# A change to a kernel

A Trainium2 kernel in raw Bass. Each change is traced through the code before it is run; then its result is given, and at the end why.

## The inputs

From the reference program:

~~~python
kernel_name = 'mk_conv_attn_hybrid_d2_conv_nchw256_r2_5fb6e2'
~~~

The reference program's inputs, by name, type and shape:

~~~text
x: float32 [8, 128, 32, 32]
L0_conv_bn_gamma: float32 [128]
L0_conv_bn_beta: float32 [128]
L0_conv_bn_mean: float32 [128]
L0_conv_bn_var: float32 [128]
L0_conv_dw_w: float32 [128]
L0_conv_pw_w: float32 [384, 128]
L0_conv_out_w: float32 [128, 128]
L0_conv_out_b: float32 [128]
L1_attn_w_qkv: float32 [384, 128]
L1_attn_w_proj: float32 [128, 128]
L1_attn_qn_w: float32 [2]
L1_attn_kn_w: float32 [2]
L1_ffn_Wr: float32 [128, 8]
L1_ffn_br: float32 [8]
L1_ffn_W1: float32 [8, 128, 128]
L1_ffn_b1: float32 [8, 128]
L1_ffn_g1: float32 [8, 128]
L1_ffn_be1: float32 [8, 128]
L1_ffn_m1: float32 [8, 128]
L1_ffn_v1: float32 [8, 128]
L1_ffn_W2: float32 [8, 128, 128]
L1_ffn_b2: float32 [8, 128]
L1_ffn_g2: float32 [8, 128]
L1_ffn_be2: float32 [8, 128]
L1_ffn_m2: float32 [8, 128]
L1_ffn_v2: float32 [8, 128]
L1_ffn_Wo: float32 [8, 128, 128]
L1_ffn_bo: float32 [8, 128]
~~~

## The kernel

This version passes the check below. Parts that the changes do not touch are left out, as marked.

~~~python
from contextlib import ExitStack
import concourse.bass as bass
from concourse import mybir
F32 = mybir.dt.float32
BF16 = mybir.dt.bfloat16
I32 = mybir.dt.int32
ACT = mybir.ActivationFunctionType
ALU = mybir.AluOpType
AX_X = mybir.AxisListType.X
ds = bass.ds
P = 128
B = 8
H = W = 32
T = H * W
HALF = T // 2
NT = T // P
# ... lines 17 to 20 left out
NE = 8
HG = 4
# ... lines 23 to 31 left out
INC = 16
QS = 256
# ... lines 34 to 36 left out
GK = W
# ... lines 38 to 59 left out
HIGH_FIRST = min(q for q, units in enumerate(QUADS) if any(t >= NT // 2 for _, t in units))
LOW_LAST = max(q for q, units in enumerate(QUADS) if any(t < NT // 2 for _, t in units))
BPC = 3
NC = NQ * HG // BPC
CW = BPC * HALF
PRING = 8
RQ = PRING * BPC // HG
VW = 3 * NH1 + P // HG
HR = P // HG
# ... lines 69 to 74 left out
            out.append([s, j, t, 1])
    return out
GPI = NH1 // HG
MISC = (5, 9)
C_AT = {(0, 0): "m0", (0, 1): "m1", (1, 0): "q0", (1, 1): "q1", (2, 0): "k0", (2, 1): "k1", (3, 0): "vb",
# ... lines 80 to 94 stand in the diff
    if (gi, slot) in C_AT and n + 1 < B:
        return "C", n + 1, C_AT[gi, slot]
    if (gi, slot) in Z_AT and n + 2 < B:
        return "Z", n + 2, Z_AT[gi, slot]
    if (gi, slot) in E_AT and n > 0:
        return "E", n - 1, E_AT[gi, slot]
# ... lines 101 to 103 left out
def last_chunk(q):
    return (HG * q + HG - 1) // BPC
# ... lines 106 to 110 left out
def hybrid_kernel(nc, a, out):
# ... lines 112 to 118 left out
    with ExitStack() as ctx:
        def sb(name, shape, dt=F32):
            return ctx.enter_context(nc.sbuf_tensor(name, shape, dt))
        def sem(name):
            return ctx.enter_context(nc.semaphore(name))
        X = sb("X", [P, B, T])
        WT = sb("WT", [P, 8 * P])
        ident = sb("ident", [P, P])
        mean_w = sb("mean_w", [P, P])
        causal = sb("causal", [P, P])
        PT = sb("PT", [P, NPR])
# ... lines 130 to 141 stand in the diff
                self.at = at
            def __call__(self, shape, dt=F32):
                n = 1
                for s in shape:
                    n *= s
# ... lines 147 to 150 left out
                assert self.at <= arena_bytes, self.at
# ... lines 152 to 159 left out
        cut = Cut()
        WR = cut([8, P])
# ... lines 162 to 164 left out
        cut = Cut(NT * NH0 * QS * 4)
        parts[0:2] = [cut([6, T], BF16) for _ in range(2)]
        rest0 = [cut([T]) for _ in range(2)]
        cut = Cut()
        E0 = [cut([NT, NH0, QS]) for _ in range(2)]
# ... lines 170 to 173 left out
        sums = cut([QS])
# ... lines 175 to 177 left out
        maxima = cut([2, NH0, GK], BF16)
        spread = cut([NT, P], BF16)
        window = cut([2 * GK - RB])
        identb = cut([P], BF16)
        cut = Cut()
# ... lines 183 to 186 left out
        cut = Cut(24 * 1024)
        PR1 = cut([PRING * CW])
        in_v = cut.at
        V1 = [cut([NT, VW]) for _ in range(2)]
# ... lines 191 to 194 left out
        spare = cut([HALF])
        dv, dev, dtmp = [cut([NT]) for _ in range(3)]
        sq_h, xc_h, xn_h = [[t[:, th * HALF:(th + 1) * HALF] for th in range(2)] for t in (sq, xc, xn)]
        Oe = [cut([T]) for _ in range(2)]
        expand = cut([2, P])
# ... lines 200 to 207 stand in the diff
        xn0 = cut([T])
        nrm0_4, spare0 = [cut([HALF]) for _ in range(2)]
        planes0 = cut([15, HALF], BF16)
        cut = Cut(104 * 1024)
        nrm0 = [cut([HALF]) for _ in range(4)] + [nrm0_4]
        dev0 = cut([NT])
        xc0_h, sq0_h, xn0_h = [[t[:, th * HALF:(th + 1) * HALF] for th in range(2)] for t in (xc0, sq0, xn0)]
        rst0 = (sq0_h[0], sq0_h[1], xc0_h[0], xc0_h[1], xn0_h[1])
        cut = Cut(24 * 1024)
# ... lines 217 to 220 left out
        cut = Cut()
        h2_first = [cut([HALF]) for _ in range(11)]
        cut = Cut(in_v)
        h2_first += [cut([HALF]) for _ in range(5)]
        cut = Cut(in_c)
        W1, W2, Wo = [cut([NE, P]) for _ in range(3)]
        cut = Cut(in_c_late)
        h2w = [cut([HALF]) for _ in range(2)]
        res = [cut([HALF]) for _ in range(2)]
        lg = cut([NT, NE])
        lw = cut([NT, NE])
        lm = cut([NT])
        ps = ctx.enter_context(nc.psum_tensor("ps", [P, 8 * HALF], F32))
        def bank(k, n=1):
            return ps[:, k * HALF:(k + n) * HALF]
# ... lines 236 to 249 left out
        w_loaded, ffn_w_loaded = sem("w_loaded"), sem("ffn_w_loaded")
        x_loaded_first, x_loaded_rest = sem("x_loaded_first"), sem("x_loaded_rest")
        ident_set, eps_set = sem("ident_set"), sem("eps_set")
# ... lines 253 to 272 left out
        e_pe, e_dve, e_pool = [sem(n) for n in ("e_pe", "e_dve", "e_pool")]
# ... lines 274 to 279 left out
        f_mm, f_dve, f_exp, f_set = [sem(n) for n in ("f_mm", "f_dve", "f_exp", "f_set")]
# ... lines 281 to 318 left out
        class Steps:
            def __init__(self, s, names):
                self.s, self.names = s, names
            def after(self, eng, i, name):
                wait(eng, self.s, i * len(self.names) + self.names.index(name) + 1)
# ... lines 324 to 326 left out
        C0P = Steps(c0_pe, ["z0", "z1", "m0", "m1", "q0", "q1", "vb", "k0", "k1", "va", "v0", "v1"])
        C0D = Steps(c0_dve, ["x0", "x1", "xc0", "xc1", "eb", "vq", "vk", "rr0", "rr1", "n0", "n1", "n2", "n3",
                             "p0", "p1", "own", "bound", "guard"] + named(["rst"], five) + ["dev"])
        C0A = Steps(c0_act, ["sq0", "sq1", "r0", "s0", "r1", "s1", "s2", "s3", "rsd0", "rsd1", "sd", "ab0", "ab1"]
                    + named(["hi", "mid"], five) + ["val0", "val1"])
        C0G = Steps(c0_pool, ["ss0", "ss1"] + named(["lo"], five))
        ZP = Steps(z_pe, ["z0", "z1"])
        ZD = Steps(z_dve, ["x0", "x1"])
        CP = Steps(c_pe, list(C_AT.values()))
        CD = Steps(c_dve, ["xc0", "xc1", "r0", "r1", "r2", "r3", "eb", "qv", "qy0"] + rounds("q", "aby", [1])
                   + ["dv0", "dv1", "dy0"] + rounds("q", "aby", [2, 3]) + ["val0", "n0", "n1", "val1", "kv", "ky0"]
                   + rounds("k", "aby", [1, 2, 3]) + ["n2", "n3", "ab0", "ab1", "ab", "bound"]
                   + named(["hi", "rst"], range(4)) + ["guard", "hi4", "rst4"] + named(["mid", "lo"], five))
# ... lines 340 to 346 stand in the diff
                C0G.after(eng, 0, "lo4")
            else:
                CD.after(eng, n - 1, "lo4")
        def hi_plane(k):
            return 3 * k
# ... lines 352 to 355 left out
        def rows(dram, n, r, k):
# ... lines 357 to 359 left out
        def _(sp):
# ... lines 361 to 363 left out
            sp.dma_start(WR[:, 4:7, :], a["L1_attn_w_qkv"].rearrange("(k p) c -> p k c", p=P)).then_inc(w_loaded, INC)
            sp.dma_start(WR[:, 7, :], a["L1_attn_w_proj"]).then_inc(w_loaded, INC)
            for k, name in enumerate(["L1_attn_qn_w", "L1_attn_kn_w"]):
                sp.dma_start(qkw[:, 2 * k:2 * k + 2],
                             a[name].rearrange("(o c) -> o c", o=1).to_broadcast([P, 2])).then_inc(w_loaded, INC)
# ... lines 369 to 375 stand in the diff
                sp.dma_start(parts0[b].rearrange("k p t -> p k t"), parts[b % 3]).then_inc(a_stored[b % 3], INC)
            def load_k(b, par):
                for tile, kinds in ((K1, (3, 4, 3)), (K2, (5, 3, 4))):
                    for r, kind in enumerate(kinds):
                        src = parts0[ds(b, 1), kind].rearrange("o (n i) t -> i (o n) t", n=NH0)
# ... lines 381 to 387 left out
            def load_v(b, par):
                sp.dma_start(V0[par], Yall[:, ds(b, 1), :].rearrange("p o t -> p (o t)")).then_inc(v_loaded[par], INC)
            def feed(i, last=False):
                for st in range(2 * STEPS):
                    g = i * (2 * STEPS) + st
                    for r, part_made in enumerate((b_rhi, b_rmid, b_rlo)):
                        sp.wait_ge(part_made, g + 1)
                        for n in range(NH0):
                            sp.dma_start(RS[st % 2][GK * r:GK * (r + 1), n, :], rec_parts[GK * n:GK * (n + 1), r, :])\
# ... lines 397 to 424 left out
            def store_stacks(n):
                for d in range(2):
# ... lines 427 to 431 left out
                    sp.dma_start(rows(qstack, n, r + 5, 1), planes[:, q + 2:q + 3, :]).then_inc(c_stored, INC)
                    sp.dma_start(rows(kstack, n, r, 3), planes[:, k:k + 3, :]).then_inc(c_stored, INC)
                    sp.dma_start(rows(kstack, n, r + 3, 2), planes[:, k:k + 2, :]).then_inc(c_stored, INC)
                    sp.dma_start(rows(kstack, n, r + 5, 1), planes[:, k:k + 1, :]).then_inc(c_stored, INC)
                last_lo(sp, n)
                g = hi_plane(4)
                sp.dma_start(rows(qstack, n, STACK, 3), planes[:, g:g + 3, :]).then_inc(c_stored, INC)
            def load_group(g, par):
                n, gi = g // GPI, g % GPI
# ... lines 441 to 446 left out
            def store_group(g, par):
                sp.wait_ge(d_ev, g * 2 + 2)
                for j in range(HG):
                    sp.dma_start(attn1[g * HG + j], Oe[par][HR * j:HR * j + 3, :]).then_inc(d_stored[par], INC)
            def load_attended(n):
                for par in range(2):
                    sp.wait_ge(d_stored[par], (n + 1) * GPI // 2 * HG * INC)
# ... lines 454 to 461 left out
            for what, first, count in (("hi", 0, 3), ("mid", 3, 2)):
                for d in range(2):
                    C0A.after(sp, 0, f"{what}{d}")
                    plane = hi_plane(d) + (what == "mid")
                    sp.dma_start(rows(qstack, 0, 6 * d + first, count),
                                 planes0[:, plane:plane + 1, :].to_broadcast([P, count, HALF])).then_inc(c_stored, INC)
            for d in range(2):
                q, k = hi_plane(d), hi_plane(2 + d)
                C0G.after(sp, 0, f"lo{d}")
                sp.dma_start(rows(qstack, 0, 6 * d + 5, 1), planes0[:, q + 2:q + 3, :]).then_inc(c_stored, INC)
                C0G.after(sp, 0, f"lo{2 + d}")
                sp.dma_start(rows(kstack, 0, 6 * d, 3), planes0[:, k:k + 3, :]).then_inc(c_stored, INC)
            g = hi_plane(4)
            C0G.after(sp, 0, "lo4")
            sp.dma_start(rows(qstack, 0, STACK, 3), planes0[:, g:g + 3, :]).then_inc(c_stored, INC)
# ... lines 477 to 480 left out
            for g in range(NG):
                n, gi = g // GPI, g % GPI
                if g + 2 < NG:
                    if gi == GPI - 2:
# ... lines 485 to 487 left out
                if n > 0 and gi == 0:
                    load_attended(n - 1)
                if n == B - 1 and gi == 3:
                    for w, name in ((W1, "L1_ffn_W1"), (W2, "L1_ffn_W2"), (Wo, "L1_ffn_Wo")):
                        sp.dma_start(w, a[name].rearrange("e d h -> d e h")).then_inc(ffn_w_loaded, INC)
                store_group(g, g % 2)
                if n + 1 < B and gi == 11:
# ... lines 495 to 500 left out
            for e in range(NE):
                sp.dma_start(wB[:, e, :], gate[e:e + 1, :].to_broadcast([P, T])).then_inc(f_wb[e], INC)
# ... lines 503 to 510 left out
        def _(pool):
            pool.memset(ident[:, :], 0.0).then_inc(ident_set, 1)
            pool.memset(causal[:, :], BIG).then_inc(ident_set, 1)
            pool.memset(mean_w[:, :], 1.0 / P).then_inc(eps_set, 1)
            pool.memset(eps_c[:, 0:1], LN_EPS).then_inc(eps_set, 1)
            pool.memset(eps_c[:, 1:2], RMS_EPS).then_inc(eps_set, 1)
            pool.memset(eps_c[:, 2:3], 0.0).then_inc(eps_set, 1)
            pool.wait_ge(ident_set, 2)
            pool.affine_select(out=ident[:, :], in_=ident[:, :], compare_op=ALU.not_equal, fill=1.0, base=0,
# ... lines 520 to 530 stand in the diff
                made[0] += 1
                ins.then_inc(b_const, 1)
                pool.wait_ge(b_const, made[0])
            constant(pool.tensor_copy(identb, ident[:, :]))
            constant(pool.memset(spread[0:3 * GK], 0.0))
            constant(pool.memset(window, 0.0))
            for par in range(2):
                constant(pool.memset(K2[par][3 * GK:P], 0.0))
            for r in range(3):
                v = flat(spread[GK * r:GK * (r + 1)]).rearrange("p (y x) -> p y x", x=GK)
                constant(pool.affine_select(out=v, in_=v, compare_op=ALU.not_equal, fill=1.0, base=0,
                                            pattern=[[-1, H], [0, GK]], channel_multiplier=1))
            for j in range(RB):
                at = GK - RB + j
                constant(pool.memset(window[GK * j:GK * (j + 1), at:at + 1], 1.0))
            pool.wait_ge(a_bn, 1)
            for par in range(2):
                v = K2[par][3 * GK:P].rearrange("p n (y x) -> p n y x", x=GK)
                constant(pool.affine_select(out=v, in_=v, compare_op=ALU.not_equal, fill=-1.0, base=0,
                                            pattern=[[0, NH0], [-1, H], [0, GK]], channel_multiplier=1))
# ... lines 551 to 565 left out
            def pool_c0():
                def squares(k):
                    C0A.after(pool, 0, f"s{2 * k + 1}")
                    pool.tensor_tensor(xn0_h[k], xn0_h[k], spare0, ALU.add).then_inc(c0_pool, 1)
# ... lines 570 to 589 left out
                for par in range(2):
                    e_v = expand[:, par, :].rearrange("p (h d) -> p h d", d=2)
                    pool.affine_select(out=e_v, in_=e_v, compare_op=ALU.not_equal, fill=1.0, base=-NH1 * par,
                                       pattern=[[-1, NH1], [0, 2]], channel_multiplier=1).then_inc(e_set, 1)
            pool_c0()
            def pool_root(steps, n, p, t_sem, first, v, y, t):
                first()
                for j in (1, 2, 3):
                    if j > 1:
                        steps.after(pool, n, f"{p}y{j - 1}")
                    pool.tensor_tensor(t, y, y, ALU.mult).then_inc(t_sem, 1)
                    steps.after(pool, n, f"{p}a{j}")
                    pool.tensor_tensor(t, t, v, ALU.mult).then_inc(t_sem, 1)
                    steps.after(pool, n, f"{p}b{j}")
                    pool.tensor_scalar(t, t, -0.5, 1.5, ALU.mult, ALU.add).then_inc(t_sem, 1)
                    steps.after(pool, n, f"{p}c{j}")
                    pool.tensor_tensor(y, y, t, ALU.mult).then_inc(t_sem, 1)
            def low_copied(g):
                pool.wait_ge(d_ev, g * 2 + 1)
            def pool_c(n):
# ... lines 610 to 615 left out
                for j, last in enumerate(("ssq", "ssk")):
# ... lines 617 to 621 left out
                    pool.tensor_tensor(xn_h[j], xn_h[j], scratch[j], ALU.add).then_inc(c_pool, 1)
# ... lines 623 to 628 left out
                pool.tensor_tensor(spare, spare, xn_h[1], ALU.add).then_inc(c_pool, 1)
            def pool_e(n):
                if n + 1 < B:
                    low_copied((n + 1) * GPI + 12)
                for th in range(2):
                    ED.after(pool, n, f"xc{th}")
                    v = num[:, th * HALF:(th + 1) * HALF]
                    pool.tensor_tensor(esq[:, th * HALF:(th + 1) * HALF], v, v, ALU.mult).then_inc(e_pool, 1)
# ... lines 637 to 645 left out
        def _(act):
# ... lines 647 to 663 left out
            for b in range(B):
# ... lines 665 to 670 left out
                act.activation(V0[b] if b < 2 else Yall[:, b, :], bank(4, 2), ACT.Copy).then_inc(a_hi, 1)
# ... lines 672 to 716 left out
            def act_c0(k):
# ... lines 718 to 734 left out
                elif k == 9:
# ... lines 736 to 739 left out
                    act.activation(dev0, bank(2)[:, 0:NT], ACT.Sqrt, bias=eps_c[:, 0:1]).then_inc(c0_act, 1)
# ... lines 741 to 758 left out
                elif k == 14:
# ... lines 760 to 765 left out
                    for d in range(2):
                        kk = hi_plane(2 + d)
                        act.dma_start(rows(kstack, 0, 6 * d + 3, 2), planes0[:, kk:kk + 2, :]).then_inc(c_stored, INC)
                        act.dma_start(rows(kstack, 0, 6 * d + 5, 1), planes0[:, kk:kk + 1, :]).then_inc(c_stored, INC)
            turns(act, act_b, act_c0)
            act.activation(eps_c[:, 4:5], eps_c[:, 2:3], ACT.Exp)
            for f in range(NG * NC):
                act.wait_ge(d_qk, f + 1)
                wait(act, d_pv, (BPC * f + BPC - 1 - RQ * HG) // HG + 1)
                at = f % PRING * CW
                act.activation(PR1[:, at:at + CW], bank(BPC * (f % 2), BPC), ACT.Exp).then_inc(d_exp, 1)
            def relu1(i, k):
# ... lines 778 to 780 left out
                act.activation(h1[k % 2], bank(k % 2), ACT.Relu, bias=cv(c_B1 + e), scale=cv(c_A1 + e)).then_inc(g_r1, 1)
            def relu2(i, k, to):
                n, e = i * (2 * NE) + k, k % NE
                act.wait_ge(g_h2, n + 1)
                act.activation(to, bank(2 + k % 2), ACT.Relu, bias=cv(c_B2 + e), scale=cv(c_A2 + e)).then_inc(g_r2, 1)
            for k in range(2 * NE):
                if k == 2 * NE - 1:
                    act.wait_ge(f_dve, 3)
                    act.activation(lw, lg, ACT.Exp).then_inc(f_exp, 1)
# ... lines 790 to 804 left out
        def _(pe):
            pe.wait_ge(ident_set, 4)
            pe.wait_ge(w_loaded, W_LOADS * INC)
            for k in range(8):
                mm = pe.transpose(ps[:, k * P:(k + 1) * P], WR[:, k, :], ident[:, :])
            mm.then_inc(w_turned, 1)
            pe.transpose(bank(2)[:, 0:NPR], PRr[0:NPR, :], ident[0:NPR, 0:NPR]).then_inc(w_turned, 1)
            pe.wait_ge(w_copied, 4)
            def pe_a(i):
                for par in range(2):
                    b = i * 2 + par
                    pe.wait_ge(a_bn, b + 1)
                    for k, w in enumerate(("q0", "k0")):
                        wait(pe, a_rest, b * 2 + (k - 1))
                        for th in range(2):
                            mm = pe.matmul(bank(2 * k + th), wt(w), half(xbn[par], th), start=True, stop=True)
                        mm.then_inc(a_mm, 1)
                    wait(pe, a_hi, b * 5 - 2)
                    for t in range(NT):
                        mm = pe.matmul(bank(4, 2)[:, t * P:(t + 1) * P], xbn[par][:, t * P:(t + 1) * P], wt("v0"),
                                       start=True, stop=True)
                    mm.then_inc(a_mm, 1)
# ... lines 827 to 830 left out
            def sums_of(i, k, K):
                if in_range(i, k, L_SUM):
# ... lines 833 to 837 left out
                    for n in range(NH0):
                        mm = pe.matmul(bank(7)[GK * n:GK * (n + 1), 0:QS],
                                       window[:, GK - RB - RB * kb:2 * GK - RB - RB * kb], E0[sl][:, kb, n, :],
                                       start=kb == 0, stop=kb == SUB - 1, skip_group_check=True)
                    mm.then_inc(b_sum, 1)
            def pe_b(i, subs):
                for k in subs:
                    K = i * TURN + k
                    if k % NH0 == 0 and in_range(i, k, L_MOVE):
# ... lines 847 to 849 left out
                        for n in range(NH0):
                            mm = pe.matmul(bank(2)[3 * GK:P, n * P:(n + 1) * P],
                                           maxima[:, (k - L_MOVE) // NH0 % 2, n, :], identb, start=True, stop=True)
                        mm.then_inc(b_moved, 1)
                    if in_range(i, k, 0):
# ... lines 855 to 862 left out
                        for r, keys in enumerate((K1, K2)):
                            mm = pe.matmul(bank(r), Q1[q // 2][D0 * r:D0 * (r + 1), n + r, at:at + P],
                                           half(keys[par][D0 * r:D0 * (r + 1), n + r, :], th), start=True, stop=True)
                        mm.then_inc(b_raw, 1)
                    if k % NH0 == 0:
                        sums_of(i, k, K)
                    for hp in range(2):
                        if in_range(i, k, L_EXP):
# ... lines 871 to 878 left out
                            for n in (2 * hp, 2 * hp + 1):
# ... lines 880 to 882 left out
                                mm = pe.matmul(o, K2[par][:, n, kb * P:(kb + 1) * P],
                                               Q2[q // 2][:, n, at:at + QS], start=False, stop=True)
                            mm.then_inc(b_qk, 1)
                        if in_range(i, k, L_NORM):
# ... lines 887 to 890 left out
                            pe.matmul(bank(4 + hp), spread[0:3 * GK, c % SUB, :],
                                      RS[c // SUB % 2][0:3 * GK, 2 * hp:2 * hp + 2, :].rearrange("p n q -> p (n q)"),
# ... lines 893 to 895 left out
                    if in_range(i, k, L_PV):
# ... lines 897 to 903 left out
                        for n in range(NH0):
                            v = kb * P + D0 * n
                            mm = pe.matmul(bank(6)[D0 * n:D0 * (n + 1), 0:QS], V0[par][:, v:v + D0], E0[sl][:, kb, n, :],
                                           start=kb == 0, stop=kb == SUB - 1, skip_group_check=True)
                        mm.then_inc(b_pv, 1)
            def columns(ap, th):
                return ap[:, th * HALF:(th + 1) * HALF]
            def variance(squares, blocks, o, t_sem):
                for t in blocks:
                    mm = pe.matmul(o[:, t:t + 1], squares[:, t * P:(t + 1) * P], mean_w[:, 0:1], start=True, stop=True)
                mm.then_inc(t_sem, 1)
            def variance_by_head(squares, o, t_sem):
                for th in range(2):
                    mm = pe.matmul(o[NH1 * th:NH1 * (th + 1), :], mean_w[:, 0:NH1], columns(squares, th),
                                   start=True, stop=True)
                mm.then_inc(t_sem, 1)
            def project(n, th, o, t_sem):
# ... lines 921 to 931 stand in the diff
                                   columns(centred, th),
                                   start=True, stop=True)
                mm.then_inc(t_sem, 1)
            def values_of(centred, th, o, t_sem):
                for t in range(NT // 2):
                    at = th * HALF + t * P
                    mm = pe.matmul(o[:, t * P:(t + 1) * P], centred[:, at:at + P], wt("v1"), start=True, stop=True)
                mm.then_inc(t_sem, 1)
            def pe_c0(k):
# ... lines 941 to 948 left out
                elif k == 3:
                    C0D.after(pe, 0, "xc1")
                    for j in range(2):
                        queries_keys(xc0, j, bank(j), c0_pe)
# ... lines 953 to 955 left out
                elif k == 7:
                    C0D.after(pe, 0, "eb")
                    C0A.after(pe, 0, "s1")
                    for j in range(2):
                        queries_keys(xc0, 2 + j, bank(j), c0_pe)
                elif k == 9:
                    pe.wait_ge(b_exp, 2 * SUB * NSTEP)
                    variance(sq0, range(NT), bank(2), c0_pe)
                elif k == 12:
                    values_of(xc0, 0, bank(3), c0_pe)
                    C0A.after(pe, 0, "sd")
                    values_of(xc0, 1, bank(2), c0_pe)
# ... lines 968 to 974 left out
            def pe_c(n, name, o):
                m = n - 1
                if name in ("m0", "m1"):
# ... lines 978 to 980 left out
                elif name in ("q0", "q1", "k0", "k1"):
                    CD.after(pe, m, "xc1")
# ... lines 983 to 986 left out
                elif name in ("va0", "va1"):
                    th = int(name[2])
                    CG.after(pe, m, "sq1")
                    variance(sq, range(th * NT // 2, (th + 1) * NT // 2), o, c_pe)
                else:
                    CD.after(pe, m, "xc1")
                    values_of(xc, int(name[1]), o, c_pe)
            def pe_e(n, name, o):
                th = int(name[-1]) if name[-1] in "01" else 0
                if name in ("y0", "y1"):
                    ED.after(pe, n, "rd")
                    pe.matmul(o, expand[:, th, :], den, start=True, stop=True).then_inc(e_pe, 1)
                elif name in ("z0", "z1"):
                    ED.after(pe, n, f"y{th}")
                    pe.matmul(o, wt("proj"), columns(num, th), start=True, stop=True).then_inc(e_pe, 1)
                elif name in ("m0", "m1"):
                    ED.after(pe, n, f"x{th}")
                    mean_of(n, th, o, e_pe)
# ... lines 1005 to 1025 stand in the diff
                g, c = f // NC, f % NC
                par = g % 2
                if c == 0:
                    pe.wait_ge(d_loaded[par], (g // 2 + 1) * D_LOADS * INC)
                wait(pe, d_exp, f - 1)
                at = BPC * (f % 2)
                banks = [(k % BPC, k // HG, k % HG) for k in range(BPC * c, BPC * c + BPC)]
                for r in range(max(len(runs(QUADS[q])) for _, q, _ in banks)):
                    for k, q, h in banks:
                        if r < len(runs(QUADS[q])):
                            s, j, t, n = runs(QUADS[q])[r]
                            mm = pe.matmul(bank(at + k)[:, s * P:(s + n) * P],
                                           Ks[par][HR * h:HR * h + QROWS, j * P:(j + 1) * P],
                                           Qs[par][HR * h:HR * h + QROWS, t * P:(t + n) * P], start=True, stop=True)
                mm.then_inc(d_qk, 1)
            def read_out(what):
# ... lines 1042 to 1046 left out
                else:
                    ED.after(pe, n, E_READ[name])
# ... lines 1049 to 1053 left out
            def values1(g, q):
                n, gi = g // GPI, g % GPI
# ... lines 1056 to 1059 left out
                if q == 0:
                    if gi == 0 and n:
# ... lines 1062 to 1072 left out
                for s, j, t, k in runs(QUADS[q]):
# ... lines 1074 to 1076 left out
                    for h in range(HG):
                        v = 3 * (gi * HG + h)
                        mm = pe.matmul(o[HR * h:HR * (h + 1), :], V1[n % 2][:, j, v:v + HR],
# ... lines 1080 to 1082 left out
                mm.then_inc(d_pv, 1)
# ... lines 1084 to 1115 left out
            pe.wait_ge(ffn_w_loaded, FFN_LOADS * INC)
# ... lines 1117 to 1125 left out
            for name in TAIL_ORDER:
# ... lines 1127 to 1132 left out
                elif name == "tr":
                    pe.wait_ge(f_dve, 6)
                    for t in range(NT):
                        mm = pe.transpose(bank(6, 2)[0:NE, t * P:(t + 1) * P], lw[:, t, :], ident[:, :])
                    mm.then_inc(f_mm, 1)
                elif name == "bias":
                    pe.wait_ge(f_dve, 7)
                    for th in range(2):
                        mm = pe.matmul(bank(4 + th), bo[:, :], wT[0:NE, th * HALF:(th + 1) * HALF], start=True, stop=True)
                    mm.then_inc(f_mm, 1)
# ... lines 1143 to 1169 left out
        def _(dve):
# ... lines 1171 to 1173 left out
            dve.tensor_scalar(cv(c_sd, NE), param("L1_ffn_v1"), BN_EPS, None, ALU.add).then_inc(param_step, 1)
# ... lines 1175 to 1190 left out
            def normalized(b):
                wait(dve, a_mm, b * 3 - 3)
                dve.tensor_scalar(xbn[b % 2], X[:, b, :], cv(c_scale0), cv(c_bias0),
                                  ALU.mult, ALU.add).then_inc(a_bn, 1)
# ... lines 1195 to 1209 left out
            def dve_b(i, subs):
                for k in subs:
                    K = i * TURN + k
                    if in_range(i, k, 0):
# ... lines 1214 to 1216 left out
                        dve.reduce_max(maxima[:, k // NH0 % 2, n:n + 2, y:y + H // 2],
                                       bank(0, 2).rearrange("p (n y x) -> p n y x", n=2, x=GK), AX_X).then_inc(b_max, 1)
# ... lines 1219 to 1234 left out
            def columns(ap, th):
                return ap[:, th * HALF:(th + 1) * HALF]
            def residual(n, th, o, t_sem):
                x = columns(X[:, n, :], th)
                dve.scalar_tensor_tensor(x, o, param("L0_conv_out_b"), x, ALU.add, ALU.add).then_inc(t_sem, 1)
            def dve_c0(k):
# ... lines 1241 to 1244 left out
                elif k == 3:
                    for th in range(2):
                        C0P.after(dve, 0, f"m{th}")
                        dve.tensor_tensor(xc0_h[th], columns(X[:, 0, :], th), bank(th), ALU.subtract).then_inc(c0_dve, 1)
                elif k == 6:
                    C0P.after(dve, 0, "vb")
                    dve.tensor_scalar(nrm0[4], bank(0), LN_EPS, RMS_EPS, ALU.add, ALU.mult).then_inc(c0_dve, 1)
                elif k == 9:
                    C0D.after(dve, 0, "eb")
                    for j in range(2):
                        C0G.after(dve, 0, f"ss{j}")
                        dve.scalar_tensor_tensor(xn0_h[j], xn0_h[j], 0.5, nrm0[4], ALU.mult, ALU.add).then_inc(c0_dve, 1)
# ... lines 1257 to 1268 left out
                elif k == 13:
                    C0D.after(dve, 0, "p1")
                    dve.tensor_tensor(xn0_h[0], xn0_h[0], xn0_h[1], ALU.add).then_inc(c0_dve, 1)
                    C0A.after(dve, 0, "ab1")
                    dve.tensor_tensor(spare0, spare0, sq0_h[0], ALU.add).then_inc(c0_dve, 1)
                    C0D.after(dve, 0, "bound")
                    dve.scalar_tensor_tensor(nrm0[4], xn0_h[0], GUARD, spare0, ALU.add, ALU.min).then_inc(c0_dve, 1)
# ... lines 1276 to 1289 left out
            def root_first(steps, n, name, t_sem, v, y):
                steps.after(dve, n, name)
                dve.tensor_scalar(y.bitcast(I32), v.bitcast(I32), -0.5, MAGIC, ALU.mult, ALU.add).then_inc(t_sem, 1)
            def root_round(steps, n, p, j, t_sem, v, y, t):
                steps.after(dve, n, p + f"y{j - 1}")
                dve.tensor_tensor(t, y, y, ALU.mult).then_inc(t_sem, 1)
                steps.after(dve, n, p + f"a{j}")
                dve.scalar_tensor_tensor(t, t, -0.5, v, ALU.mult, ALU.mult).then_inc(t_sem, 1)
                steps.after(dve, n, p + f"b{j}")
                dve.scalar_tensor_tensor(y, t, 1.5, y, ALU.add, ALU.mult).then_inc(t_sem, 1)
# ... lines 1300 to 1302 left out
            def dve_c(n, name, o):
                m = n - 1
                CP.after(dve, m, name)
                if name in ("m0", "m1"):
# ... lines 1307 to 1309 left out
                    dve.tensor_tensor(xc_h[th], columns(X[:, n, :], th), o, ALU.subtract).then_inc(c_dve, 1)
                elif name in ("q0", "q1", "k0", "k1"):
                    dve.tensor_copy(nrm[("q0", "q1", "k0", "k1").index(name)], o).then_inc(c_dve, 1)
                elif name == "vb":
                    dve.tensor_scalar(nrm[4], o, LN_EPS, RMS_EPS, ALU.add, ALU.mult).then_inc(c_dve, 1)
# ... lines 1315 to 1328 left out
            def dve_c_window(n, gi):
# ... lines 1330 to 1335 left out
                def begun(j):
# ... lines 1337 to 1339 left out
                    dve.scalar_tensor_tensor(xn_h[j], xn_h[j], 0.5, nrm[4], ALU.mult, ALU.add).then_inc(c_dve, 1)
# ... lines 1341 to 1355 left out
                elif gi == 8:
# ... lines 1357 to 1363 left out
                    dve.scalar_tensor_tensor(xn_h[0], xn_h[1], cv(c_ck + 1), xn_h[0], ALU.mult, ALU.add).then_inc(c_dve, 1)
# ... lines 1365 to 1371 left out
                elif gi == 10:
                    CG.after(dve, m, "own")
                    dve.scalar_tensor_tensor(nrm[4], spare, GUARD, xn_h[0], ALU.add, ALU.min).then_inc(c_dve, 1)
# ... lines 1375 to 1381 left out
                elif gi == 11:
# ... lines 1383 to 1386 left out
            def dve_e(n, use_name, o):
                name = E_READ[use_name]
                th = int(name[-1]) if name[-1] in "01" else 0
                EP.after(dve, n, use_name)
                if name in ("y0", "y1"):
                    y = columns(num, th)
                    dve.tensor_tensor(y, y, o, ALU.mult).then_inc(e_dve, 1)
                elif name in ("x0", "x1"):
                    x = columns(X[:, n, :], th)
                    dve.tensor_tensor(x, x, o, ALU.add).then_inc(e_dve, 1)
                elif name in ("xc0", "xc1"):
                    dve.tensor_tensor(columns(num, th), columns(X[:, n, :], th), o, ALU.subtract).then_inc(e_dve, 1)
                elif use_name in ("va0", "va1"):
                    at = int(use_name[2]) * NT // 2
                    dve.tensor_scalar(ev[:, at:at + NT // 2], o[:, at:at + NT // 2], LN_EPS, None, ALU.add)\
                        .then_inc(e_dve, 1)
                    if at:
                        root_first(ED, n, "ev1", e_dve, ev, edev)
                    if at and n + 1 == B:
                        ED.after(dve, n, "ey0")
                        for j in (1, 2, 3):
                            if j > 1:
                                EG.after(dve, n, f"ey{j - 1}")
                            dve.tensor_tensor(etmp, edev, edev, ALU.mult).then_inc(e_pool, 1)
                            EG.after(dve, n, f"ea{j}")
# ... lines 1412 to 1428 stand in the diff
            def between(g, slot):
                what = use(g, slot)
                if what is None:
                    return
                kind, n, name = what
# ... lines 1434 to 1439 left out
            def experts_norms():
                for c_A, c_B, k in ((c_A1, c_B1, "1"), (c_A2, c_B2, "2")):
# ... lines 1442 to 1445 left out
                    chain(dve.tensor_tensor(cv(c_B, NE), cv(c_B, NE), param("L1_ffn_be" + k), ALU.add))
            def copy_out(g, hh):
                if hh == 0:
                    wait(dve, d_stored[g % 2], g // 2 * (HG * INC))
# ... lines 1450 to 1452 left out
                dve.tensor_copy(columns(Oe[g % 2], hh), bank(6 + hh)).then_inc(d_ev, 1)
            m3 = causal[:, :].rearrange("p (o t) -> p o t", o=1).to_broadcast([P, HG, P])
            for g in range(NG):
                n, gi = g // GPI, g % GPI
                for q in range(NQ):
                    if MASKS[q]:
                        dve.wait_ge(d_exp, g * NC + (last_chunk(q) + 1))
                        at = (g * NQ + q) % RQ * HG * HALF
                        pr = PR1[:, at:at + HG * HALF].rearrange("p (h c) -> p h c", h=HG)
                        for s, (j, t) in enumerate(QUADS[q]):
                            if j == t:
                                v = pr[:, :, s * P:(s + 1) * P]
                                dve.tensor_tensor(v, v, m3, ALU.min).then_inc(d_mask, 1)
                    if q == 0 and g:
                        copy_out(g - 1, 1)
                    if q == LOW_LAST:
# ... lines 1469 to 1474 stand in the diff
                        if n and gi == 2:
                            divisors(n - 1)
                        between(g, 1)
# ... lines 1478 to 1488 stand in the diff
            dve.reduce_max(lm, lg, AX_X).then_inc(f_dve, 1)
            dve.wait_ge(f_dve, 2)
            dve.tensor_tensor(lg, lg, per_token(lm), ALU.subtract).then_inc(f_dve, 1)
            dve.wait_ge(f_exp, 1)
# ... lines 1493 to 1501 left out
            def biased(i, th):
                x = X[:, ds(i, 1), th * HALF:(th + 1) * HALF].rearrange("p o t -> p (o t)")
                dve.tensor_tensor(x, x, half(bias_w, th), ALU.add).then_inc(f_biased, 1)
            def result(i, th):
                dve.wait_ge(f_biased, i * 2 + (th + 1))
                wait(dve, out_stored[th], i * INC)
                dve.tensor_tensor(res[th], bank(4 + th),
                                  X[:, ds(i, 1), th * HALF:(th + 1) * HALF].rearrange("p o t -> p (o t)"),
                                  ALU.add).then_inc(g_res, 1)
# ... lines 1511 to 1556 left out
~~~

## The check

Each version is built for the chip and then run in the instruction-level simulator with its race detector on. The run must end, and the outputs must be finite and agree with the reference within bounds. A version can fail by a data race, a semaphore race, a deadlock, NaN or inf, wrong values, a read of memory that it has not written, or a refusal by the build. The simulator fills memory that was never written with NaN and refuses most reads of bytes that still belong to an earlier tile.

## Change 1, to the kernel above

~~~diff
--- before.py
+++ after.py
@@ -80,15 +80,15 @@
         (3, 1): "va0", (4, 0): "va1", (5, 0): "v0", (5, 1): "v1"}
 Z_AT = {(6, 0): "z0", (6, 1): "z1"}
 E_AT = {(8, 0): "y0", (8, 1): "y1", (10, 0): "z0", (10, 1): "z1", (11, 0): "m0", (11, 1): "m1", (12, 1): "va0",
-        (13, 0): "va1", (14, 0): "turn", (14, 1): "w0", (15, 0): "w1", (15, 1): "lg"}
+        (13, 0): "va1", (14, 1): "w0", (15, 0): "w1", (15, 1): "lg"}
 C_READ = {"m0": "xc0", "m1": "xc1", "q0": "r0", "q1": "r1", "k0": "r2", "k1": "r3", "vb": "eb", "va0": "dv0",
           "va1": "dy0", "v0": "val0", "v1": "val1"}
 E_READ = {"y0": "y0", "y1": "y1", "z0": "x0", "z1": "x1", "m0": "xc0", "m1": "xc1", "va0": "ev0", "va1": "ey0",
-          "turn": "dt", "w0": "Y0", "w1": "Y1", "lg": "lg"}
+          "w0": "Y0", "w1": "Y1", "lg": "lg"}
 MAGIC = 1597463007.0
 TAIL_ORDER = ["f0", "f1", "f2", "f3", "f4", "f5", "f6", "y0", "y1", "f7", "f8", "z0", "z1", "f9", "f10", "m0", "m1", "f11",
-             "f12", "va0", "va1", "f13", "turn", "f14", "w0", "w1", "lg", "f15", "tr", "f16", "bias"]
-TAIL_BANK = {"y0": 6, "y1": 7, "z0": 4, "z1": 5, "m0": 6, "m1": 7, "va0": 4, "va1": 5, "turn": 6, "w0": 7, "w1": 4,
+             "f12", "va0", "va1", "f13", "f14", "w0", "w1", "lg", "f15", "tr", "f16", "bias"]
+TAIL_BANK = {"y0": 6, "y1": 7, "z0": 4, "z1": 5, "m0": 6, "m1": 7, "va0": 4, "va1": 5, "w0": 7, "w1": 4,
              "lg": 5, "tr": 6, "bias": 4}
 def use(g, slot):
     n, gi = g // GPI, g % GPI
@@ -130,12 +130,11 @@
         CV = sb("CV", [P, 64])
         qkw = sb("qkw", [P, 4])
         br_b = sb("br_b", [P, NE])
-        Wr = sb("Wr", [P, NE])
+        Wr = sb("Wr", [P, P // HG])
         bo = sb("bo", [NE, P])
         eps_c = sb("eps_c", [P, 5])
-        sel = sb("sel", [P, NE, P])
         Yall = sb("Yall", [P, B, T])
-        arena_bytes = 133 * 1024
+        arena_bytes = 135 * 1024
         arena = sb("arena", [P, arena_bytes // 4])
         class Cut:
             def __init__(self, at=0):
@@ -200,8 +199,7 @@
         num, esq = [cut([T]) for _ in range(2)]
         den = cut([HALF])
         ev, edev, etmp = [cut([NT]) for _ in range(3)]
-        edev_t = cut([P])
-        lgsum = cut([NT, NE])
+        lgsum = cut([HALF])
         cut = Cut(64 * 1024)
         xc0, sq0 = [cut([T]) for _ in range(2)]
         cut = Cut(80 * 1024)
@@ -340,7 +338,7 @@
         CG = Steps(c_pool, ["sq0", "sq1", "s0", "s1", "ssq", "s2", "s3", "ssk"] + rounds("d", "abcy", [1, 2, 3])
                    + ["p0", "p1", "own"])
         EP = Steps(e_pe, list(E_AT.values()))
-        ED = Steps(e_dve, ["rd", "y0", "y1", "x0", "x1", "xc0", "xc1", "ev0", "ev1", "ey0", "dt", "Y0", "Y1", "lg"])
+        ED = Steps(e_dve, ["rd", "y0", "y1", "x0", "x1", "xc0", "xc1", "ev0", "ev1", "ey0", "dg0", "dg1", "Y0", "Y1", "lg"])
         EG = Steps(e_pool, ["sq0", "sq1"] + rounds("e", "abcy", [1, 2, 3]))
         def last_lo(eng, n):
             if n == 0:
@@ -369,7 +367,7 @@
             sp.dma_start(br_b[:, :],
                          a["L1_ffn_br"].rearrange("(o c) -> o c", o=1).to_broadcast([P, NE])).then_inc(w_loaded, INC)
             sp.dma_start(X[:, 2:B, :], x_v[:, 2:B, :]).then_inc(x_loaded_rest, INC)
-            sp.dma_start(Wr[:, :], a["L1_ffn_Wr"]).then_inc(ffn_w_loaded, INC)
+            sp.dma_start(Wr[:, 0:NE], a["L1_ffn_Wr"]).then_inc(ffn_w_loaded, INC)
             sp.dma_start(bo[:, :], a["L1_ffn_bo"]).then_inc(ffn_w_loaded, INC)
             def store_parts(b):
                 sp.wait_ge(a_lo, b * 2 + 2)
@@ -520,11 +518,7 @@
                                pattern=[[-1, P]], channel_multiplier=1).then_inc(ident_set, 1)
             pool.affine_select(out=causal[:, :], in_=causal[:, :], compare_op=ALU.is_ge, fill=0.0, base=0,
                                pattern=[[1, P]], channel_multiplier=-1).then_inc(ident_set, 1)
-            pool.memset(sel[0:NE, :, :], 0.0).then_inc(f_set, 1)
-            pool.wait_ge(f_set, 1)
-            pool.affine_select(out=sel[0:NE, :, :], in_=sel[0:NE, :, :], compare_op=ALU.not_equal, fill=1.0,
-                               base=0, pattern=[[-1, NE], [0, P]], channel_multiplier=1).then_inc(f_set, 1)
-            pool.wait_ge(f_set, 2)
+            pool.memset(Wr[:, NE:P // HG], 0.0).then_inc(f_set, 1)
             pool.wait_ge(ident_set, 4)
             made = [0]
             def constant(ins):
@@ -921,11 +915,6 @@
                 pe.matmul(o, wt("out"), columns(Yall[:, n, :], th), start=True, stop=True).then_inc(t_sem, 1)
             def mean_of(n, th, o, t_sem):
                 pe.matmul(o, mean_w[:, :], columns(X[:, n, :], th), start=True, stop=True).then_inc(t_sem, 1)
-            def widen(rows, th, o, t_sem):
-                for t in range(NT // 2):
-                    mm = pe.matmul(o[:, t * P:(t + 1) * P], sel[0:NT, th * NT // 2 + t, :], rows[0:NT, :],
-                                   start=True, stop=True)
-                mm.then_inc(t_sem, 1)
             def queries_keys(centred, k, o, t_sem):
                 for th in range(2):
                     mm = pe.matmul(o[NH1 * th:NH1 * (th + 1), :], wt("qk1")[:, NH1 * k:NH1 * (k + 1)],
@@ -1005,21 +994,30 @@
                 elif name in ("va0", "va1"):
                     EG.after(pe, n, "sq1")
                     variance(esq, range(th * NT // 2, (th + 1) * NT // 2), o, e_pe)
-                elif name == "turn":
-                    EG.after(pe, n, "ey3")
-                    pe.transpose(o[0:NT, 0:P], edev, ident[:, :]).then_inc(e_pe, 1)
                 elif name in ("w0", "w1"):
-                    ED.after(pe, n, "dt")
-                    widen(edev_t, th, o, e_pe)
+                    ED.after(pe, n, f"dg{th}")
+                    pe.matmul(o, mean_w[:, :], columns(esq, th), start=True, stop=True).then_inc(e_pe, 1)
+                elif n + 1 < B:
+                    ED.after(pe, n, "Y1")
+                    for half_at in range(2):
+                        mm = pe.matmul(o[GK * half_at:GK * (half_at + 1), :], Wr[:, :], columns(Yall[:, n, :], half_at),
+                                       start=True, stop=True)
+                    mm.then_inc(e_pe, 1)
                 else:
+                    ED.after(pe, n - 1, "lg")
+                    for t in range(NT):
+                        r = GK * (t // (NT // 2))
+                        pe.matmul(o[:, t * NE:(t + 1) * NE], lgsum[r:r + NE, t % (NT // 2) * P:(t % (NT // 2) + 1) * P],
+                                  ident[r:r + NE, r:r + NE], start=True, stop=False, skip_group_check=True)
                     ED.after(pe, n, "Y1")
                     for t in range(NT):
-                        mm = pe.matmul(o[:, t * NE:(t + 1) * NE], Yall[:, n, t * P:(t + 1) * P], Wr[:, :],
-                                       start=True, stop=True)
+                        mm = pe.matmul(o[:, t * NE:(t + 1) * NE], Yall[:, n, t * P:(t + 1) * P], Wr[:, 0:NE],
+                                       start=False, stop=True, skip_group_check=True)
                     mm.then_inc(e_pe, 1)
             pe.wait_ge(b_out, NSTEP)
             pe.wait_ge(b_norm, 2 * SUB * NSTEP)
-            pe.wait_ge(f_set, 2)
+            pe.wait_ge(f_set, 1)
+            pe.wait_ge(ffn_w_loaded, 2 * INC)
             ZD.after(pe, 0, "x1")
             C0A.after(pe, 0, "val1")
             def scores1(f):
@@ -1412,17 +1410,21 @@
                             dve.scalar_tensor_tensor(etmp, etmp, -0.5, ev, ALU.mult, ALU.mult).then_inc(e_pool, 1)
                             EG.after(dve, n, f"eb{j}")
                             dve.scalar_tensor_tensor(edev, etmp, 1.5, edev, ALU.add, ALU.mult).then_inc(e_pool, 2)
-                elif name == "dt":
-                    dve.tensor_copy(edev_t[0:NT, :], o[0:NT, 0:P]).then_inc(e_dve, 1)
                 elif name in ("Y0", "Y1"):
                     dve.tensor_tensor(columns(Yall[:, n, :], th), columns(num, th), o, ALU.mult).then_inc(e_dve, 1)
-                else:
-                    v = o[:, 0:NT * NE].rearrange("p (t e) -> p t e", e=NE)
-                    if n == 0:
-                        dve.tensor_copy(lgsum, v).then_inc(e_dve, 1)
-                    else:
-                        ED.after(dve, n - 1, "lg")
-                        dve.tensor_tensor(lgsum, lgsum, v, ALU.add).then_inc(e_dve, 1)
+                elif n == 0:
+                    dve.tensor_copy(lgsum[0:2 * GK, :], o[0:2 * GK, :]).then_inc(e_dve, 1)
+                elif n + 1 < B:
+                    ED.after(dve, n - 1, "lg")
+                    dve.tensor_tensor(lgsum[0:2 * GK, :], lgsum[0:2 * GK, :], o[0:2 * GK, :], ALU.add).then_inc(e_dve, 1)
+            def diagonals(n):
+                EG.after(dve, n, "ey3")
+                for th in range(2):
+                    v = edev[:, th * NT // 2:(th + 1) * NT // 2].rearrange("p (t o) -> p t o", o=1)
+                    dve.scalar_tensor_tensor(columns(esq, th).rearrange("p (t c) -> p t c", c=P),
+                                             v.to_broadcast([P, NT // 2, P]), float(P),
+                                             ident[:, :].rearrange("p (o c) -> p o c", o=1)
+                                             .to_broadcast([P, NT // 2, P]), ALU.mult, ALU.mult).then_inc(e_dve, 1)
             def divisors(n):
                 dve.wait_ge(e_loaded, (n + 1) * E_LOADS * INC)
                 dve.reciprocal(den, den).then_inc(e_dve, 1)
@@ -1469,6 +1471,8 @@
                         copy_out(g, 0)
                         if g == 0:
                             experts_norms()
+                        if n and gi == 14:
+                            diagonals(n - 1)
                         between(g, 0)
                         if n + 1 < B:
                             dve_c_window(n + 1, gi)
@@ -1478,11 +1482,13 @@
             copy_out(NG - 1, 1)
             divisors(B - 1)
             for name in E_AT.values():
+                if name == "w0":
+                    diagonals(B - 1)
                 dve_e(B - 1, name, bank(TAIL_BANK[name]))
             def per_token(ap):
                 return ap.rearrange("p (t o) -> p t o", o=1).to_broadcast([P, NT, NE])
-            ED.after(dve, B - 1, "lg")
-            dve.scalar_tensor_tensor(lg, lgsum, 1.0 / B,
+            EP.after(dve, B - 1, "lg")
+            dve.scalar_tensor_tensor(lg, bank(TAIL_BANK["lg"])[:, 0:NT * NE].rearrange("p (t e) -> p t e", e=NE), 1.0 / B,
                                      br_b[:, :].rearrange("p (o e) -> p o e", o=1).to_broadcast([P, NT, NE]),
                                      ALU.mult, ALU.add).then_inc(f_dve, 1)
             dve.wait_ge(f_dve, 1)
~~~

### Trace

1. Hunks in order.
   - E_AT, E_READ, TAIL_ORDER and TAIL_BANK drop "turn".
   - Wr widens from [P, 8] to [P, 32], `sel` goes, and the arena grows from 133 to 135 KiB.
   - `edev_t` goes and `lgsum` becomes [HALF].
   - ED replaces "dt" with "dg0", "dg1".
   - The Wr DMA goes to columns 0:8. Pool zeroes Wr columns 8:32, and f_set falls from two increments to one.
   - `widen` goes. PE w0/w1 read esq through mean_w. PE lg gets two forms, one for n < 7 and one for n = 7.
   - PE waits f_set 1 and ffn_w_loaded 2*INC.
   - DVE lg gets a row layout, and `diagonals` is added at gi == 14 and in the tail.
   - The final `lg` reads bank 5 directly.

2. Space. `edev_t` was 512 B and the old lgsum 8*8*4 = 256 B, 768 B in all. The new lgsum is 2048 B, so that cut grows by 1280 B while the arena grows by 2048 B. Outside the arena `sel` frees 4096 B per partition and Wr adds 96 B. The total falls, so space closes.

3. Semaphore counts.
   - E_AT now has y0 y1 z0 z1 m0 m1 va0 va1 w0 w1 lg, 11 names, and PE increments e_pe once for each.
   - ED has 15 names. Per batch DVE increments rd, y0, y1, x0, x1, xc0, xc1, ev0, ev1, ey0 (from `root_first`), dg0, dg1, Y0, Y1, lg.
   - For n = 7 `dve_e(7, "lg")` increments nothing. The last printed wait on it, `ED.after(dve, B - 1, "lg")`, has become `EP.after(dve, B - 1, "lg")`. For n = 7 PE waits `ED.after(pe, n - 1, "lg")`, that is 6*15+15 = 105, which batch 6 supplies. The counts agree.

4. Can DVE hang in `diagonals(n - 1)` at gi 14? It waits EG "ey3". Pool's root needs ey0, made at (13,0) by the same DVE stream earlier, and its pacing wait is `low_copied((n + 1) * GPI + 12)`, also earlier. In the tail, DVE runs the rounds itself for n = 7: 1 + 1 + 2 increments on e_pool for each of three rounds is 12, which matches `rounds("e", "abcy", [1, 2, 3])`. PE w0 at (14,1) needs dg0, issued in the q == LOW_LAST branch before `between(g, 1)`. No cycle is visible.

5. Is esq free when `diagonals` overwrites it? Its readers are the variance matmuls va0 and va1, and DVE passed `EP.after(dve, n, "va1")` before. The next writer is Pool in the next batch, after ED xc0. DVE reaches that only after Y1, which waited for PE w1. The overwrite and the reuse are ordered.

6. Arithmetic of w0. esq[k, t*128+c] = edev[k,t] * 128 * ident[k,c]. Multiplying by mean_w = 1/128 and summing over k gives edev[c,t] on every output partition, which is what `widen` gave. The operands are SBUF, and the output is one 512-column bank. This is right.

7. Wr. The DMA writes columns 0:8 and the memset columns 8:32, so they are disjoint. PE waits for both: `pe.wait_ge(f_set, 1)` and `pe.wait_ge(ffn_w_loaded, 2 * INC)`. Could the expert loads meet the 32? They are issued at n == B - 1, gi == 3, after `store_group` waits on d_ev, which needs PE beyond this wait. Only Wr and bo can supply the count.

8. lg for n < 7. Two matmuls with M = 32 write o[0:32, :] and o[32:64, :], each start=True. The Trainium skill's PSUM page makes the clear per bank and 32-partition quadrant, so the halves are independent. DVE reads o[0:64, :], all written. lgsum rows 0:8 hold tokens 0:512, and rows 32:40 hold tokens 512:1024. Correct.

9. lg for n = 7, first loop. At t = 0, r = 0: lgsum[0:8, 0:128] transposed by ident[0:8, 0:8] lands in o[:, 0:8], start=True. At t = 3 it is o[:, 24:32]. At t = 4, r = 32: lgsum[32:40, 0:128] with ident[32:40, 32:40], a diagonal block, lands in o[:, 32:40]. At t = 7 it is o[:, 56:64]. The index mapping is right, and each call carries `start=True, stop=False, skip_group_check=True`.

10. Do the partial sums survive to the second loop? All eight writes go to one bank (bank 5, TAIL_BANK["lg"]) and all four quadrants. On the PSUM page, a first_mm matmul clears the has_written bits of the whole 2 KiB bank over the quadrants it writes, not just its own columns. So:
    - after t = 0, columns 0:8 are set;
    - after t = 1, columns 0:8 are clear and 8:16 set;
    - after t = 7, only 56:64 are set, while the data of 0:56 stands with clear bits.

    The second loop issues `start=False`. At t = 0 the bits of columns 0:8 are clear, so the Yall product overwrites the lgsum value. The same holds through t = 6. At t = 7 the bits are set and it accumulates. Seven of eight token blocks keep batch 7's logits alone.

11. Does that differ from the older start=True patterns? `variance` and `values_of` use start=True for many column blocks of one bank but never add to them afterwards. `sums_of` and the PV loop keep groups open in distinct 32-partition quadrants. The new loop is one where a cleared group is resumed in shared quadrants, and skip_group_check asks for no group check.

12. Another question on the same loop: t = 3 uses rows 0:8 and t = 4 rows 32:40, two row tiles writing one bank with nothing between them. The PSUM page names that as a collision between row tiles. Whether the simulator overlaps the two is not shown. The risk is real for hardware but less certain than step 10.

13. Effect on the output. `lg` = bank 5 times 1/B plus br. For tokens 0 to 895 the sum over eight batches becomes one batch's term divided by 8. These logits feed reduce_max, the Exp and the gate `wT` that weights every expert for every batch. The values stay finite, since the bytes are written and the max is subtracted. Gates for 7/8 of the tokens are wrong; only a loose bound or very small logits could hide it.

14. Weighing. Counts, space, esq reuse and Wr coverage close. The written-bits loss in step 10 happens on every schedule. The row-tile overlap in step 12 is possible and ranks second. The forecast is that the run ends with finite outputs that disagree with the reference.

Verdict before the run: it gives wrong values (chance of passing: 12 in 100).

### Result

The version failed with a data race.

~~~text
PsumBankConflict: PSUM bank conflict (core 0): PE WRITE(ps) and the earlier PE WRITE(ps) both use PSUM bank 5, partitions 0-31, and nothing orders them: the earlier instruction is PE instruction #18184 and engine PE is only synchronized with PE instructions through #18175. PSUM collision: two Tensor Engine matmuls from different row tiles (stationary operands at SBUF partitions 0 and 32, tiling mode 32x128) write the same PSUM bank quadrant (partitions 0-127 and 0-127) without ordering. The PE array runs different row tiles of one tiling mode concurrently; on trn2 this is NRT error 1004 (PSUM_COLLISION) at 4 or more fp32 columns per matmul and silently wrong sums at 1-2 columns.
Prior Instruction I-31187 :  PE Matmult out=[dt.float32@ps_set+2584:[[4096, 128], [1, 8]]] in=[dt.float32@ident_set:[[128, 8], [1, 8]], dt.float32@arena_set+33456:[[34560, 8], [1, 128]]] start_tensor_calc=True stop_tensor_calc=False tile_size=(32, 128) tile_position=(0, 0) 
Current Instruction I-31188 :  PE Matmult out=[dt.float32@ps_set+2592:[[4096, 128], [1, 8]]] in=[dt.float32@ident_set+4128:[[128, 8], [1, 8]], dt.float32@arena_set+1138992:[[34560, 8], [1, 128]]] start_tensor_calc=True stop_tensor_calc=False tile_size=(32, 128) tile_position=(32, 0) 
~~~

## Trying a fix

Step 12: I-31187 is t = 3 (`ident` from partition 0), I-31188 is t = 4 (partition 32), both bank 5. Reading `lgsum[0:2 * GK]` at every t leaves one row tile. Step 10's loss hides behind it; `start=t == 0` supplies one clear only.

~~~diff
--- before.py
+++ after.py
@@ -1008,6 +1008,6 @@
                     for t in range(NT):
                         r = GK * (t // (NT // 2))
-                        pe.matmul(o[:, t * NE:(t + 1) * NE], lgsum[r:r + NE, t % (NT // 2) * P:(t % (NT // 2) + 1) * P],
-                                  ident[r:r + NE, r:r + NE], start=True, stop=False, skip_group_check=True)
+                        pe.matmul(o[:, t * NE:(t + 1) * NE], lgsum[0:2 * GK, t % (NT // 2) * P:(t % (NT // 2) + 1) * P],
+                                  ident[0:2 * GK, r:r + NE], start=t == 0, stop=False, skip_group_check=True)
                     ED.after(pe, n, "Y1")
                     for t in range(NT):
~~~

All eight matmuls use rows 0:64, and `ident[0:2 * GK, r:r + NE]` selects the same eight rows as before. Rows 8:32 and 40:64 of `lgsum` are written and zero, because `Wr` is padded with zeros. After one clear, t = 1 to 7 overwrite and set their bits, so the second loop adds everywhere. No count or space changes. The risk is the switch from 64-row to 128-row tiles in bank 5, or a fault in the parts left out. Chance of passing: 85 in 100.

The patched version passed the check.

The pass confirms that one row position and `start=t == 0` together satisfy the check; neither was run alone, and the patched version was not run on a chip. The patch cures the fault: the writes of tokens 512:1024 no longer come from a second row tile. It adds no wait and keeps the change whole.

## Why change 1 failed

The rule is in the message and in the Trainium skill's PSUM page: different row tiles may not write the same quadrant of one bank at the same time, and software must order them. Before the change, "lg" took all 128 partitions of `Yall` and `Wr` and DVE kept the sum, so there was neither a second row tile nor a sum to resume in the bank.

A chip is harmed too: the page measured error 1004 at 4 or more fp32 columns, and each write here has 8.

The trace in hindsight. Step 12 had the pair exactly but ranked it second with "Whether the simulator overlaps the two is not shown". The printed code already gave the ground for ranking it first: partition starts 0 and 32, K = 8, one bank, and no `wait` inside the loop. The conflict is met in the first loop, before any lost sum could reach an output. So step 14's forecast that the run ends with finite outputs, and the verdict of wrong values drawn from it, were false: the run stopped at the data race.

Step 10's arithmetic stands by the PSUM page and would give wrong values on a chip; as a simulator outcome it was not run. The patched version lacks that fault. Step 13's "one batch's term divided by 8" follows from step 10 and was likewise not run.

To carry over. When matmuls of one tiling mode take their operands from different row tiles, 32 or 64 rows deep, and write the same quadrant of one PSUM bank, look for a wait between the row tiles, since PE queue order does not keep them apart. When the same change also accumulates later, check which start flags clear the bank, and rank the row-tile pair first if it is issued first.
